# A change to a kernel

A Trainium2 kernel in raw Bass. Each change is traced through the code before it is run; then its result is given, and at the end why.

## The inputs

From the reference program:

~~~python
kernel_name = 'mk_flamingo_gated_d1_seqx_r8_1b50e6'
~~~

The reference program's inputs, by name, type and shape:

~~~text
x: float32 [32, 64, 256]
ctx_2048: float32 [32, 64, 256]
mask_BxSx4224_bf0: bool [32, 64, 528]
g_xattn: float32 [1]
g_ffn: float32 [1]
L0_xattn_wq: float32 [256, 256]
L0_xattn_wk: float32 [256, 256]
L0_xattn_wv: float32 [256, 256]
L0_xattn_wo: float32 [256, 256]
L0_ffn_gate_w: float32 [8, 256]
L0_ffn_expert_fc1: float32 [8, 176, 256]
L0_ffn_expert_fc2: float32 [8, 176, 256]
L0_ffn_expert_proj: float32 [8, 256, 176]
L0_ffn_shared_fc1: float32 [704, 256]
L0_ffn_shared_fc2: float32 [704, 256]
L0_ffn_shared_proj: float32 [256, 704]
L0_ffn_shared_gate_w: float32 [1, 256]
~~~

## The kernel

This version passes the check below. Parts that the changes do not touch are left out, as marked.

~~~python
from contextlib import ExitStack
import concourse.bass as bass
from concourse import mybir
P = 128
N_TOK, D = 2048, 256
KD = D // P
SEQ = 64
CH = 512
N_CH = N_TOK // CH
TPC = CH // P
N_T = N_TOK // P
N_E, TOP = 8, 2
# ... lines 13 to 16 left out
F_S = 704
S_FULL = F_S // P
# ... lines 19 to 29 stand in the diff
SW_W = SFC_W + S_BLK * D
SW_PIECE = SW_W // N_CH
EFC_W = N_E * KD * 2 * F_E
EPJ_W = N_E * 2 * D
E_PER_CH = 5
E_PIECES = 2 * E_PER_CH
E_PIECE = 973
EW_W = E_PIECES * E_PIECE
assert EW_W >= EFC_W + EPJ_W and SW_PIECE * N_CH == SW_W
C_ID = 0
C_HALF = C_ID + P
C_EPS = C_HALF + TPC
# ... lines 42 to 51 stand in the diff
U32 = mybir.dt.uint32
I32 = mybir.dt.int32
ALU = mybir.AluOpType
ACT = mybir.ActivationFunctionType
AX_X = mybir.AxisListType.X
def ds(start, size):
    return slice(start, start + size) if isinstance(start, int) else bass.ds(start, size)
# ... lines 59 to 62 left out
def build(nc, x, ctx_t, wa, sw, ew, rw, gates, consts, rconsts, out):
    with ExitStack() as stack:
        def sb(name, shape, dt):
            return stack.enter_context(nc.sbuf_tensor(name, shape, dt))
        def sem(name):
# ... lines 68 to 74 stand in the diff
        out_c = out.rearrange("(c j p) d -> c p j d", j=TPC, p=P)
        EW = [sb(f"ew_{s}", [P, EW_W], F32R) for s in ("hi", "lo")]
        SW = [sb(f"sw_{s}", [P, SW_W], F32R) for s in ("hi", "lo")]
        XT = [sb(f"xt_{s}", [P, N_CH, KD, CH], F32R) for s in ("hi", "lo")]
# ... lines 79 to 93 left out
        XN = sb("xn2_all", [P, N_T, ROW], F32)
        ST = sb("weight_stage", [P, 2, 1024], F32)
        STF = ST[:].rearrange("p r n -> p (r n)")[:, 0:SW_PIECE]
        WK = sb("work", [P, 6400], F32)
        C = sb("consts_sb", [P, C_W], F32)
        RWF = sb("router_f", [P, KD, RW_COLS], F32)
        G = sb("gates_sb", [P, 2], F32)
        TG = sb("tanh_gates", [P, 2], F32)
# ... lines 102 to 112 stand in the diff
        STH = WK[:, 0:1024].rearrange("p (r n) -> p r n", r=2)
        SHF = WK[:, 1024:2048].rearrange("p (r n) -> p r n", r=2)
        SX2 = WK[:, 2048:3072].rearrange("p (j n) -> p j n", j=TPC)
        EY = WK[:, 3072:4096].rearrange("p (r n) -> p r n", r=4)
        EX = WK[:, 4096:4096 + 4 * ROW].rearrange("p (r n) -> p r n", r=4)
# ... lines 118 to 120 left out
        XNR = XN[:, :, 0:D]
        PAY = sb("payload", [P, TOP, N_T, 2], F32)
        IX = sb("dest_of_slot", [P, SLOT_TILES], U32)
        WS = sb("weight_of_slot", [P, SLOT_TILES], F32)
        st1 = sb("ln1_stats", [P, TPC, 6], F32)
# ... lines 126 to 128 left out
        mv2 = sb("ln2_mean_var", [P, TPC, 2], F32)
        rs2 = sb("ln2_rstd", [P, TPC], F32)
        nmx = sb("neg_max", [P, 2], F32)
# ... lines 132 to 150 stand in the diff
        d_zl = [sem(f"d_zload{c}") for c in range(N_CH)]
        g_pay, g_c1, e_ix = map(sem, ("g_payload", "g_c1", "e_ix"))
        zeroed, tanh_g, rw_hi, rw_lo = map(sem, ("zeroed", "tanh_g", "rw_hi", "rw_lo"))
        wa_hi, wa_lo, sw_hi, sw_lo, ew_hi, ew_lo = map(
            sem, ("wa_hi", "wa_lo", "sw_hi", "sw_lo", "ew_hi", "ew_lo"))
        p_vo, a_wvo, v_wvo = map(sem, ("p_wvo", "a_wvo", "v_wvo"))
        p_xt, p_qk, p_v, p_sc, p_pt, p_av, p_x2t, p_rt, p_lg = map(
            sem, ("p_xt", "p_qk", "p_v", "p_sc", "p_pt", "p_av", "p_x2t", "p_rt", "p_lg"))
        a_xt, a_ct, a_qk, a_v, a_exp, a_pt, a_x2t, a_lg = map(
            sem, ("a_xt", "a_ct", "a_qk", "a_v", "a_exp", "a_pt", "a_x2t", "a_lg"))
        v_st1, v_mv1, v_xn, v_xt, v_qk, v_v, v_mx, v_pt = map(
            sem, ("v_st1", "v_mv1", "v_xn", "v_xt", "v_qk", "v_v", "v_mx", "v_pt"))
# ... lines 163 to 169 stand in the diff
        e_xh, e_th, e_hh, e_y = map(sem, ("e_xh", "e_th", "e_hh", "e_y"))
        e_xl, e_h, e_hl = map(sem, ("e_xl", "e_h", "e_hl"))
        v_c2 = sem("v_c2")
        block = stack.enter_context(nc.Block())
        LAST = N_CH - 1
# ... lines 175 to 182 left out
        def at_least(eng, semaphore, n):
            if n > 0:
                eng.wait_ge(semaphore, n)
        @block.sync
        def _(sp):
            sp.dma_start(XA, x[0]).then_inc(d_x, 16)
            for i in range(2):
                sp.dma_start(ST[:, i, :], wa[:, i * 1024:(i + 1) * 1024]).then_inc(d_wa[i], 16)
            sp.dma_start(CR, ctx_t[0]).then_inc(d_ct, 16)
            sp.dma_start(XB, x[0]).then_inc(d_xb, 16)
            sp.dma_start(RC, rconsts).then_inc(d_rc, 16)
            for c in range(N_CH):
                if c == 0:
                    sp.wait_ge(wa_hi, 4)
# ... lines 197 to 222 stand in the diff
            sp.wait_ge(d_x2, 16 * N_CH)
            def load_residual(s):
                sp.wait_ge(d_z, 16 * s)
                sp.dma_start(SX2, x2_d[s]).then_inc(d_sx2, 16)
# ... lines 227 to 230 left out
            for n in range(E_PIECES):
# ... lines 232 to 250 stand in the diff
            sp.wait_ge(d_z, 16 * PRE)
            for c in range(PRE):
                sp.dma_start(XNR[:, c * TPC:(c + 1) * TPC, :], z_d[c]).then_inc(d_zl[c], 16)
            def e_step(s, u, m):
# ... lines 255 to 261 stand in the diff
                sp.wait_ge(d_ey[r], 16 * len(range(r, SLOT_TILES, 4)))
            for c in range(N_CH):
                for i in range(TOP):
                    sp.dma_start(Y2[i][:, c * TPC:(c + 1) * TPC, :], y2_t[i, c]).then_inc(d_y[i][c], 16)
            for c in range(LAST):
                sp.wait_ge(v_c2, c + 1)
                sp.dma_start(out_c[c], XNR[:, c * TPC:(c + 1) * TPC, :]).then_inc(d_out, 16)
# ... lines 269 to 273 left out
        def _(pe):
# ... lines 275 to 281 left out
            def transposed(src, p, done):
                for j in (2 * p, 2 * p + 1):
                    for k in range(KD):
                        o = k * 2 * P + (j % 2) * P
                        last = nc.tensor.transpose(B[p][:, o:o + P], src[:, j, k * P:(k + 1) * P], ident)
                last.then_inc(done, 1)
# ... lines 288 to 291 left out
            def scores(c, j):
                waits = [(0, a_exp, ring(4 * c, j))]
# ... lines 294 to 299 left out
            def values(c, j):
                waits = [(0, v_v, 4 * c + j - 1)] if j >= 2 else [(0, v_qk, 4 * c + 3 + j)]
# ... lines 302 to 314 left out
            def attend(c, j):
                waits = [(0, a_pt, 4 * c + j + 1), (0, v_x2, 4 * c + j - 1),
                         (1, v_v, 4 * c + j + 1), (2, v_pt, 4 * c + j + 1)]
                if j < 2 and c > 0:
                    waits = waits + [(0, a_lg, c) if j == 0 else (0, v_lg, c)]
                last = chain(B[6 + j % 2][:, 0:D],
                             [(PT[a][:, j % 2, x, :], VO[b][:, j, x, :]) for x in range(2) for a, b in THREE], waits)
                last.then_inc(p_av, 1)
            def second_norm(c):
                pe.wait_ge(v_pt, 4 * c + 4)
                for p in range(2):
# ... lines 326 to 332 stand in the diff
                             [(RW[a][:, k, :], XT[b][:, c, k, :]) for k in range(KD) for a, b in THREE], waits)
                last.then_inc(p_rt, 1)
            def logits(c):
                pe.wait_ge(a_lg, c + 1)
                for j in range(TPC):
# ... lines 338 to 343 stand in the diff
                             [(WA[a][:, 2, k, m * P:(m + 1) * P], WA[b][:, 3, k, :]) for k in range(KD) for a, b in THREE],
# ... lines 345 to 349 left out
            for c in range(N_CH):
                for i in range(4):
                    w, m = i // 2, i % 2
                    waits = [(0, v_qk, 4 * c + i - 1)] if i >= 2 else [(0, v_v, 4 * c)]
                    if i == 0:
                        waits += [(0, a_xt, 2 * c + 2), (1, v_xt, 2 * c + 2)]
                        if c == 0:
                            waits += [(0, wa_hi, 4), (2, wa_lo, 4)]
                    last = chain(B[2 + i % 2][:],
                                 [(WA[a][:, w, k, m * P:(m + 1) * P], XNT[b][:, k, :]) for k in range(KD) for a, b in THREE],
                                 waits)
# ... lines 361 to 366 stand in the diff
                scores(c, 0)
# ... lines 368 to 410 left out
            pe.wait_ge(sw_hi, N_CH)
# ... lines 412 to 430 stand in the diff
                    if n >= 2:
# ... lines 432 to 436 left out
            pe.wait_ge(v_z, 4 * PRE)
# ... lines 438 to 490 left out
        def _(act):
# ... lines 492 to 529 left out
            def second_norm(c):
                for p in range(2):
                    act.wait_ge(p_x2t, 2 * c + p + 1)
# ... lines 533 to 537 left out
                copy(LGT, B[6][0:N_E + 1, :]).then_inc(a_lg, 1)
# ... lines 539 to 544 stand in the diff
                for p in range(2):
# ... lines 546 to 554 left out
                for i in range(4):
                    act.wait_ge(p_qk, 4 * c + i + 1)
                    if i < 2:
                        copy(QT[0][:, i, :], B[2 + i % 2][:], scale=D ** -0.5).then_inc(a_qk, 1)
                    else:
# ... lines 560 to 566 stand in the diff
                probs_hi(c, 0)
                if c > 0:
                    logits(c - 1)
# ... lines 570 to 575 stand in the diff
                v_hi(c, 3)
# ... lines 577 to 585 stand in the diff
                at_least(act, v_h, 6 * s + j - 1)
                nc.scalar.activation(STH[0:rows, j % 2, :], B[pair(s, j)][0:rows, :], ACT.Silu).then_inc(a_th, 1)
                act.wait_ge(v_h, 6 * s + j + 1)
                at_least(act, p_pj, 6 * s + j - 1)
                copy(SH[0][0:rows, j % 2, :], SHF[0:rows, j % 2, :]).then_inc(a_hh, 1)
                if piece:
                    n = s * E_PER_CH + j - 1
                    act.wait_ge(d_ew[n % 2], 16 * (n // 2) + 16)
                    copy(EW[0][:, n * E_PIECE:(n + 1) * E_PIECE], ST[:, n % 2, 0:E_PIECE]).then_inc(ew_hi, 1)
# ... lines 595 to 627 left out
        def _(dve):
            def sub(dst, src, hi):
                return nc.vector.tensor_tensor(dst, src, hi.bitcast(F32), ALU.subtract)
            def ln1_stats(c):
                dve.wait_ge(d_x, c * 16 + 16)
                for j in range(TPC):
                    last = nc.vector.bn_stats(st1[:, j, :], XA[:, j, :])
                last.then_inc(v_st1, 1)
                dve.wait_ge(v_st1, c + 1)
                for j in range(TPC):
                    last = nc.vector.bn_aggr(mv1[:, j, :], st1[:, j, :])
                last.then_inc(v_mv1, 1)
            def ln1_apply(c):
                dve.wait_ge(g_rs1, c + 1)
                for j in range(TPC):
                    nc.vector.tensor_scalar(XA[:, j, :], XA[:, j, :], mv1[:, j, 0:1], rs1[:, j:j + 1],
                                            ALU.subtract, ALU.mult).then_inc(v_xn, 1)
# ... lines 645 to 658 left out
            def residual(c, j):
# ... lines 660 to 665 left out
                nc.vector.scalar_tensor_tensor(out=XB[:, j, :], in0=B[6 + j % 2][:, 0:D],
                                               scalar=rden[:, j:j + 1], in1=XB[:, j, :],
                                               op0=ALU.mult, op1=ALU.add).then_inc(v_x2, 1)
                dve.wait_ge(v_x2, 4 * c + j + 1)
                nc.vector.bn_stats(st2[:, j, :], XB[:, j, :]).then_inc(v_st2, 1)
            def aggregate(c, p):
                dve.wait_ge(v_st2, 4 * c + 2 * p + 2)
                for j in (2 * p, 2 * p + 1):
                    last = nc.vector.bn_aggr(mv2[:, j, :], st2[:, j, :])
# ... lines 675 to 685 stand in the diff
                    dve.wait_ge(a_x2t, 2 * c + p + 1)
                    sub(XT[1][:, c, :, p * 2 * P:(p + 1) * 2 * P], B[p][:].rearrange("p (k n) -> p k n", k=KD),
                        XT[0][:, c, :, p * 2 * P:(p + 1) * 2 * P]).then_inc(v_x2t, 1)
            def logits(c):
# ... lines 690 to 700 stand in the diff
            for n, w in enumerate((2, 3, 0, 1)):
                dve.wait_ge(wa_hi, n + 1)
                src = ST[:, w // 2, (w % 2) * KD * D:(w % 2 + 1) * KD * D].rearrange("p (k n) -> p k n", k=KD)
                if w == 3:
                    nc.vector.scalar_tensor_tensor(out=WA[1][:, w, :, :], in0=src, scalar=TG[:, 0:1],
                                                   in1=WA[0][:, w, :, :].bitcast(F32),
                                                   op0=ALU.mult, op1=ALU.subtract).then_inc(wa_lo, 1)
# ... lines 708 to 710 left out
            for c in range(N_CH):
                for p in range(2):
                    dve.wait_ge(a_xt, 2 * c + p + 1)
                    sub(XNT[1][:, :, p * 2 * P:(p + 1) * 2 * P], B[p][:].rearrange("p (k n) -> p k n", k=KD),
# ... lines 715 to 720 stand in the diff
                    dve.wait_ge(rw_hi, 1)
# ... lines 722 to 733 left out
                if c > 0:
# ... lines 735 to 753 stand in the diff
                residual(c, 1)
# ... lines 755 to 757 left out
                residual(c, 3)
# ... lines 759 to 835 stand in the diff
                t = slice(c * TPC, (c + 1) * TPC)
                nc.vector.tensor_tensor(XNR[:, t, :], XNR[:, t, :], Y2[1][:, t, :], ALU.add).then_inc(v_c2, 1)
            def s_block(s, j):
                rows = P if j < S_FULL else S_REST
                h2 = B[pair(s, j) + 1][0:rows, :] if j < S_FULL else B[pair(s, j)][S_REST:2 * S_REST, :]
                dve.wait_ge(a_th, 6 * s + j + 1)
                at_least(dve, v_hl, 6 * s + j - 1)
                nc.vector.tensor_tensor(SHF[0:rows, j % 2, :], STH[0:rows, j % 2, :], h2, ALU.mult).then_inc(v_h, 1)
                dve.wait_ge(a_hh, 6 * s + j + 1)
                sub(SH[1][0:rows, j % 2, :], SHF[0:rows, j % 2, :], SH[0][0:rows, j % 2, :]).then_inc(v_hl, 1)
# ... lines 846 to 849 left out
            def s_sums(s):
# ... lines 851 to 855 left out
                else:
                    dve.wait_ge(v_c2, N_CH)
                for t in range(TPC):
                    T = s * TPC + t
# ... lines 860 to 874 stand in the diff
                        expert_weights(s * E_PER_CH + j - 1)
            s_sums(PRE - 1)
# ... lines 877 to 910 left out
        def _(pool):
# ... lines 912 to 915 left out
            def rstd1(c):
                pool.wait_ge(v_mv1, c + 1)
                pool.wait_ge(v_xn, 4 * c)
                rstd(mv1, rs1, 0, TPC, g_var1, g_rs1, c + 1)
            def rstd2(c, p):
                pool.wait_ge(v_mv2, 2 * c + p + 1)
                pool.wait_ge(v_xn2, 4 * c)
                rstd(mv2, rs2, 2 * p, 2 * p + 2, g_var2, g_rs2, 2 * c + p + 1)
            def cached_lo(c):
                pool.wait_ge(a_ct, c + 1)
                for k in range(KD):
                    last = nc.gpsimd.tensor_tensor(KC[1][:, k, :, OLD, :], CR[:, k, :].rearrange("p (j n) -> p j n", j=TPC),
# ... lines 928 to 958 stand in the diff
                nc.gpsimd.indirect_dma_start(out=y2_d, out_offset=bass.IndirectOffsetOnAxis(ap=IX[:, n:n + 1], axis=0),
                                             in_=EY[:, n % 4, :], in_offset=None).then_inc(d_ey[n % 4], 16)
            for c in range(N_CH):
                t = slice(c * TPC, (c + 1) * TPC)
                pool.wait_ge(d_zl[c], 16)
                pool.wait_ge(d_y[0][c], 16)
# ... lines 965 to 973 stand in the diff
def layout(inputs):
    import numpy as np
    a = {k: np.asarray(v) for k, v in inputs.items()}
# ... lines 977 to 1001 left out
    ew = np.zeros((P, EW_W), f)
# ... lines 1003 to 1008 left out
    consts[:, C_ID:C_ID + P] = np.eye(P)
    consts[:, C_HALF:C_EPS] = -0.5
    consts[:, C_EPS:C_TOK] = EPS
# ... lines 1012 to 1022 stand in the diff
    import concourse.bacc as bacc
# ... lines 1024 to 1032 left out
~~~

## The check

Each version is built for the chip and then run in the instruction-level simulator with its race detector on. The run must end, and the outputs must be finite and agree with the reference within bounds. A version can fail by a data race, a semaphore race, a deadlock, NaN or inf, wrong values, a read of memory that it has not written, or a refusal by the build. The simulator fills memory that was never written with NaN and refuses most reads of bytes that still belong to an earlier tile. The race detector takes semaphore waits and drains, with what follows from them, as order. Queue order serves between TensorE's matmuls and transposes, except in the row-tile case below; on another engine it does not order a compute instruction's write after an earlier compute instruction's read, whatever the distance. It also counts as data races, when nothing orders them, two engines on one PSUM bank and 32-partition quadrant, reads included; two matmuls from different row tiles of one tiling mode into one bank and quadrant; and two Pool instructions in which different Q7 cores both read or both write the same 16 partitions, the cores being counted from each operand's start partition. A wait on an engine's compute instruction covers its earlier compute instructions. Most reads of SBUF or PSUM bytes last written under another tensor's name are refused, padding included.

## Change 1, to the kernel above

~~~diff
--- before.py
+++ after.py
@@ -19,11 +19,13 @@
 S_REST = F_S - S_FULL * P
 S_BLK = S_FULL + 1
 EPS = 1e-5
-PRE = 3
+PRE = 2
 ROW = 272
 PAD = 1e6
 SLOT_TILES = (N_TOK * TOP + N_E * (P - 1)) // P
 SLOTS = SLOT_TILES * P
+CAP = N_TOK + P
+VOID = N_E * CAP
 WA_W = 4 * KD * D
 SFC_BLKS = 2 * S_FULL + 1
 SFC_W = KD * SFC_BLKS * P
@@ -42,10 +44,15 @@
 C_TOK = C_EPS + TPC
 C_DUM = C_TOK + TOP * N_T
 C_W = C_DUM + SLOT_TILES
-R_IOTA, R_THR, R_SCAN = 0, N_E * N_T, 2 * N_E * N_T
-R_TRI = 3 * N_E * N_T
+R_IOTA = 0
+R_THR = R_IOTA + N_E * TPC
+R_SCAN = R_THR + N_E * N_T
+R_ONES = R_SCAN + N_E * (TPC + 1)
+R_BASE = R_ONES + N_E
+R_TRI = R_BASE + N_E
 R_TILE = R_TRI + 2 * P
-R_W = R_TILE + SLOT_TILES * N_E
+R_ROW = R_TILE + SLOT_TILES * N_E
+R_W = R_ROW + SLOT_TILES
 RW_COLS = 72
 F32 = mybir.dt.float32
 F32R = mybir.dt.float32r
@@ -68,7 +75,7 @@
             return stack.enter_context(nc.semaphore(name))
         x2_d = nc.dram_tensor("x2_d", [N_CH, P, TPC, D], F32, kind="Internal").ap()
         z_d = nc.dram_tensor("z_d", [N_CH, P, TPC, D], F32, kind="Internal").ap()
-        xs_d = nc.dram_tensor("xs_d", [SLOTS, ROW], F32, kind="Internal").ap()
+        xs_d = nc.dram_tensor("xs_d", [VOID + P, ROW], F32, kind="Internal").ap()
         y2_d = nc.dram_tensor("y2_d", [TOP * N_TOK + SLOTS, D], F32, kind="Internal").ap()
         y2_t = y2_d[0:TOP * N_TOK, :].rearrange("(i c j p) d -> i c p j d", i=TOP, c=N_CH, j=TPC)
         out_t = out.rearrange("(t p) d -> t p d", p=P)
@@ -102,11 +109,13 @@
         XA = WK[:, 0:1024].rearrange("p (j n) -> p j n", j=TPC)
         XB = WK[:, 1024:2048].rearrange("p (j n) -> p j n", j=TPC)
         CR = WK[:, 2048:3072].rearrange("p (k n) -> p k n", k=KD)
-        X2N = WK[:, 3072:4096].rearrange("p (j n) -> p j n", j=TPC)
         LGT = WK[0:N_E + 1, 4096:4608]
         PR = WK[:, 4608:5120].rearrange("p (r x s n) -> p r x s n", r=2, x=2, s=2)
-        rt = WK[:, 4096:4864].rearrange("p (i n) -> p i n", i=6)
-        M = WK[:, 4864:5120].rearrange("p (i n) -> p i n", i=TOP)
+        RT = WK[:, 3072:3072 + 9 * N_E * TPC].rearrange("p (i n) -> p i n", i=9)
+        SX = WK[:, 3360:3360 + N_E * (TPC + 1)].rearrange("p (e j) -> p e j", e=N_E)
+        CUM = WK[:, 3400:3400 + N_E * (TPC + 1)].rearrange("p (e j) -> p e j", e=N_E)
+        RS = WK[:, 3440:3504].rearrange("p (i n) -> p i n", i=8)
+        ROWS = WK[0:1, 3504:4096]
         RC = WK[:, 5120:5120 + R_W]
         V8 = WK[:, 6072:6200].rearrange("p (t e) -> p t e", e=N_E)
         I8 = WK[:, 6200:6328].bitcast(U32).rearrange("p (t e) -> p t e", e=N_E)
@@ -132,19 +141,24 @@
         den = sb("softmax_sum", [P, TPC], F32)
         rden = sb("softmax_scale", [P, TPC], F32)
         LG = sb("logits", [P, N_T, N_E + 1], F32)
-        rsm = sb("route_small", [P, 8, N_T], F32)
+        PADROW = sb("pad_row", [P, ROW], F32)
         POS = sb("slot_of_pair", [P, TOP, N_T], U32)
         GS = sb("shared_gate", [P, N_T], F32)
         EIDF = sb("expert_of_tile_f", [1, SLOT_TILES + 1], F32)
         EID = sb("expert_of_tile", [1, SLOT_TILES + 1], I32)
-        ECMP = ST[0:1, 1, 0:SLOT_TILES * N_E]
+        ROF = sb("row_of_tile_f", [1, SLOT_TILES + 1], F32)
+        ROFI = sb("row_of_tile", [1, SLOT_TILES + 1], I32)
+        ENDI = sb("end_of_expert", [1, N_E], I32)
+        MASK = WK[0:1, 4096:4096 + SLOT_TILES * N_E].rearrange("p (i e) -> p i e", e=N_E)
+        PROD = WK[0:1, 4608:4608 + SLOT_TILES * N_E].rearrange("p (i e) -> p i e", e=N_E)
         B = [stack.enter_context(nc.psum_tensor(f"bank{i}", [P, 512], F32)) for i in range(8)]
         ident = C[:, C_ID:C_ID + P]
         d_const, d_rw, d_x, d_xb, d_ct, d_rc = map(sem, ("d_const", "d_rw", "d_x", "d_xb", "d_ct", "d_rc"))
-        d_sw, d_x2, d_xn = map(sem, ("d_sw", "d_x2", "d_xn"))
+        d_sw, d_x2 = map(sem, ("d_sw", "d_x2"))
         d_wa, d_ew = ([sem(f"d_{n}{i}") for i in range(2)] for n in ("wa", "ew"))
         d_zero, d_sx2, d_z, d_out = map(sem, ("d_zero", "d_sx2", "d_z", "d_out"))
-        d_sc = [sem(f"d_scatter{h}") for h in range(2)]
+        d_sc = [sem(f"d_scatter{c}") for c in range(N_CH)]
+        d_pad = sem("d_pad")
         d_ex = [sem(f"d_ex{i}") for i in range(4)]
         d_ey = [sem(f"d_ey{i}") for i in range(4)]
         d_y = [[sem(f"d_y{i}_{c}") for c in range(N_CH)] for i in range(TOP)]
@@ -163,7 +177,8 @@
         v_rd, v_x2, v_st2, v_mv2, v_xn2, v_x2t, v_lg = map(
             sem, ("v_rd", "v_x2", "v_st2", "v_mv2", "v_xn2", "v_x2t", "v_lg"))
         g_var1, g_rs1, g_var2, g_rs2, g_ct = map(sem, ("g_var1", "g_rs1", "g_var2", "g_rs2", "g_ct"))
-        v_r, a_r, p_r, v_pos, v_eid = map(sem, ("v_route", "a_route", "p_route", "v_pos", "v_eid"))
+        v_r, v_sh, a_r, a_gs, v_oh, p_r, v_pos, v_eid = map(
+            sem, ("v_route", "v_shift", "a_route", "a_gate", "v_onehot", "p_route", "v_pos", "v_eid"))
         p_fc, p_pj, a_th, a_hh, v_h, v_hl, v_z = map(
             sem, ("p_fc", "p_pj", "a_th", "a_hh", "v_h", "v_hl", "v_z"))
         e_xx, e_fc, e_hx, e_pj = map(sem, ("e_xx", "e_fc", "e_hx", "e_pj"))
@@ -197,26 +212,23 @@
                     sp.wait_ge(wa_lo, 4)
                     sp.dma_start(STF, sw[:, 0:SW_PIECE]).then_inc(d_sw, 16)
                     sp.wait_ge(zeroed, 1)
-                    sp.dma_start(xs_d.rearrange("(n p) d -> p n d", p=P),
-                                 XN[:, N_T - 1:N_T, :].broadcast_to([P, SLOT_TILES, ROW])).then_inc(d_zero, 16)
+                    sp.dma_start(xs_d[VOID:VOID + P, :], PADROW[:]).then_inc(d_zero, 16)
                 if c < LAST:
                     sp.wait_ge(p_xt, 2 * c + 2)
                     sp.dma_start(XA, x[c + 1]).then_inc(d_x, 16)
                     sp.wait_ge(a_ct, c + 1)
                     sp.wait_ge(g_ct, c + 1)
                     sp.dma_start(CR, ctx_t[c + 1]).then_inc(d_ct, 16)
-                sp.wait_ge(v_x2, 4 * c + 4)
-                sp.dma_start(x2_d[c], XB).then_inc(d_x2, 16)
-                sp.wait_ge(v_xn2, 4 * c + 4)
-                if c == LAST:
-                    sp.wait_ge(d_zero, 16)
-                sp.dma_start(XNR[:, c * TPC:(c + 1) * TPC, :], X2N).then_inc(d_xn, 16)
                 if c < LAST:
-                    sp.wait_ge(d_x2, 16 * c + 16)
-                    sp.dma_start(XB, x[c + 1]).then_inc(d_xb, 16)
                     sp.wait_ge(sw_hi, c + 1)
                     sp.wait_ge(sw_lo, c + 1)
                     sp.dma_start(STF, sw[:, (c + 1) * SW_PIECE:(c + 2) * SW_PIECE]).then_inc(d_sw, 16)
+                sp.wait_ge(v_x2, 4 * c + 4)
+                sp.dma_start(x2_d[c], XB).then_inc(d_x2, 16)
+                if c < LAST:
+                    sp.wait_ge(d_x2, 16 * c + 16)
+                    sp.wait_ge(v_xn2, 4 * c + 4)
+                    sp.dma_start(XB, x[c + 1]).then_inc(d_xb, 16)
             sp.wait_ge(sw_hi, N_CH)
             sp.wait_ge(sw_lo, N_CH)
             sp.wait_ge(p_v, N_T)
@@ -232,19 +244,31 @@
                 if n >= 2:
                     sp.wait_ge(ew_hi, n - 1)
                     sp.wait_ge(ew_lo, n - 1)
-                elif n == 1:
+                sp.dma_start(ST[:, n % 2, 0:E_PIECE], ew[:, n * E_PIECE:(n + 1) * E_PIECE]).then_inc(d_ew[n % 2], 16)
+                if n == 5:
                     sp.wait_ge(v_eid, 1)
-                sp.dma_start(ST[:, n % 2, 0:E_PIECE], ew[:, n * E_PIECE:(n + 1) * E_PIECE]).then_inc(d_ew[n % 2], 16)
+                    end = sp.alloc_register("end_of_expert")
+                    for e in range(N_E):
+                        sp.reg_load(end, ENDI[0:1, e:e + 1])
+                        row = sp.snap(end, min_val=0, max_val=VOID - P)
+                        sp.dma_start(xs_d[bass.ds(row, P), :], PADROW[:]).then_inc(d_pad, 16)
                 if n == E_PER_CH + 1:
                     store_sums(0)
                     load_residual(1)
             for c in range(1, PRE - 1):
                 store_sums(c)
                 load_residual(c + 1)
-            for h in range(2):
-                sp.wait_ge(d_sc[h], 16 * N_T)
+            for c in range(N_CH):
+                sp.wait_ge(d_sc[c], 16 * TOP * TPC)
+            sp.wait_ge(d_pad, 16 * N_E)
+            sp.wait_ge(d_zero, 16)
+            first = sp.alloc_register("row_of_tile")
+            def load_tile(i):
+                sp.reg_load(first, ROFI[0:1, i:i + 1])
+                row = sp.snap(first, min_val=0, max_val=VOID)
+                sp.dma_start(EX[:, i % 4, :], xs_d[bass.ds(row, P), :]).then_inc(d_ex[i % 4], 16)
             for i in range(4):
-                sp.dma_start(EX[:, i, :], xs_d[i * P:(i + 1) * P, :]).then_inc(d_ex[i], 16)
+                load_tile(i)
             store_sums(PRE - 1)
             for c in range(PRE, N_CH):
                 sp.dma_start(XNR[:, c * TPC:(c + 1) * TPC, :], x2_d[c]).then_inc(d_zl[c], 16)
@@ -255,7 +279,7 @@
                 if s + 4 < SLOT_TILES:
                     sp.wait_ge(e_xx, s + 1)
                     sp.wait_ge(e_ix, s + 1)
-                    sp.dma_start(EX[:, u, :], xs_d[ds((s + 4) * P, P), :]).then_inc(d_ex[u], 16)
+                    load_tile(s + 4)
             e_steps(e_step)
             sp.wait_ge(e_y, SLOT_TILES)
             for r in range(4):
@@ -326,7 +350,7 @@
                     pe.wait_ge(v_xn2, 4 * c + 2 * p + 2)
                     if c < LAST:
                         pe.wait_ge(v_xt, 2 * (c + 1) + p + 1)
-                    transposed(X2N, p, p_x2t)
+                    transposed(XN[:, c * TPC:(c + 1) * TPC, :], p, p_x2t)
             def router(c):
                 waits = [(0, v_x2t, 2 * c + 2), (0, rw_lo, 1), (0, v_x2, 4 * c + 4)]
                 last = chain(B[6][0:RW_COLS, :],
@@ -338,6 +362,18 @@
                     last = nc.tensor.transpose(B[7][:, j * 16:j * 16 + N_E + 1], LGT[:, j * P:(j + 1) * P],
                                                ident[0:N_E + 1, 0:N_E + 1])
                 last.then_inc(p_lg, 1)
+            def route(c):
+                pe.wait_ge(v_oh, c + 1)
+                pe.wait_ge(d_rc, 16)
+                if c > 0:
+                    pe.wait_ge(v_pos, c)
+                nc.tensor.matmul(B[7][:, D:D + N_E * TPC], RC[:, R_TRI:R_TRI + P], SX[:, :, 1:TPC + 1], start=True, stop=False)
+                last = nc.tensor.matmul(B[7][:, D:D + N_E * TPC], RC[:, R_TRI + P:R_TRI + 2 * P], CUM[:, :, 0:TPC],
+                                        start=False, stop=True)
+                if c == LAST:
+                    last = nc.tensor.matmul(B[7][:, D + P:D + P + N_E], RC[:, R_TRI + P:R_TRI + 2 * P], CUM[:, :, TPC],
+                                            start=True, stop=True)
+                last.then_inc(p_r, 1)
             pe.wait_ge(wa_hi, 2)
             for m in range(KD):
                 last = chain(B[4][:, m * D:(m + 1) * D],
@@ -361,6 +397,8 @@
                     last.then_inc(p_qk, 1)
                 if c > 0:
                     second_norm(c - 1)
+                    if c > 1:
+                        route(c - 2)
                 elif c == 0:
                     pe.wait_ge(v_wvo, 1)
                     pe.wait_ge(a_wvo, 1)
@@ -412,19 +450,13 @@
             pe.wait_ge(sw_lo, N_CH)
             pe.wait_ge(v_v, 4 * N_CH)
             fc(0, 0)
+            route(LAST - 1)
             second_norm(LAST)
             router(LAST)
             logits(LAST)
             fc(0, 1)
             fc(0, 2)
-            pe.wait_ge(v_lg, N_CH)
-            pe.wait_ge(d_rc, 16)
-            pe.wait_ge(v_r, R_MASK)
-            for i in range(2):
-                last = nc.tensor.matmul(B[7][:, i * P:(i + 1) * P], RC[:, R_TRI + i * P:R_TRI + (i + 1) * P], rt[:, 4, :],
-                                        start=True, stop=True)
-            last.then_inc(p_r, 1)
-            pe.wait_ge(v_r, R_READ)
+            route(LAST)
             def blocks(s0, s1, ahead):
                 order = [(s, j) for s in range(s0, s1) for j in range(S_BLK)]
                 for n in range(ahead, len(order) + 2):
@@ -539,6 +571,9 @@
             def shared_hi(c):
                 act.wait_ge(d_sw, 16 * c + 16)
                 copy(SW[0][:, c * SW_PIECE:(c + 1) * SW_PIECE], STF).then_inc(sw_hi, 1)
+            def route_exp(c):
+                act.wait_ge(v_sh, c + 1)
+                nc.scalar.activation(RT[:, 1, :], RT[:, 0, :], ACT.Exp).then_inc(a_r, 1)
             cached_hi(0)
             for c in range(N_CH):
                 act.wait_ge(p_qk, 4 * c)
@@ -560,7 +595,6 @@
                         copy(KC[0][:, i - 2, :, NEW, :], B[2 + i % 2][:].rearrange("p (j n) -> p j n", j=TPC)).then_inc(a_qk, 1)
                 if c > 0:
                     second_norm(c - 1)
-                shared_hi(c)
                 exps(c, 0)
                 exps(c, 1)
                 v_hi(c, 0)
@@ -570,6 +604,9 @@
                 exps(c, 2)
                 v_hi(c, 1)
                 probs_hi(c, 1)
+                if c > 0:
+                    route_exp(c - 1)
+                shared_hi(c)
                 exps(c, 3)
                 v_hi(c, 2)
                 probs_hi(c, 2)
@@ -577,9 +614,9 @@
                 probs_hi(c, 3)
             second_norm(LAST)
             logits(LAST)
-            act.wait_ge(v_r, R_SHIFT)
-            nc.scalar.activation(rt[:, 1, :], rt[:, 0, :], ACT.Exp).then_inc(a_r, 1)
-            nc.scalar.activation(GS[:], LG[:, :, N_E], ACT.Tanh, scale=0.5).then_inc(a_r, 1)
+            route_exp(LAST)
+            act.wait_ge(v_lg, N_CH)
+            nc.scalar.activation(GS[:], LG[:, :, N_E], ACT.Tanh, scale=0.5).then_inc(a_gs, 1)
             def s_block(s, j, piece):
                 rows = P if j < S_FULL else S_REST
                 act.wait_ge(p_fc, 6 * s + j + 1)
@@ -675,11 +712,8 @@
                 last.then_inc(v_mv2, 1)
             def ln2_apply(c, p):
                 dve.wait_ge(g_rs2, 2 * c + p + 1)
-                if p == 0:
-                    dve.wait_ge(p_x2t, 2 * c)
-                    dve.wait_ge(d_xn, 16 * c)
                 for j in (2 * p, 2 * p + 1):
-                    nc.vector.tensor_scalar(X2N[:, j, :], XB[:, j, :], mv2[:, j, 0:1], rs2[:, j:j + 1],
+                    nc.vector.tensor_scalar(XNR[:, c * TPC + j, :], XB[:, j, :], mv2[:, j, 0:1], rs2[:, j:j + 1],
                                             ALU.subtract, ALU.mult).then_inc(v_xn2, 1)
             def second_norm(c):
                 for p in range(2):
@@ -690,11 +724,94 @@
                 dve.wait_ge(p_lg, c + 1)
                 nc.vector.tensor_copy(LG[:, c * TPC:(c + 1) * TPC, :],
                                       B[7][:, 0:TPC * 16].rearrange("p (j n) -> p j n", j=TPC)[:, :, 0:N_E + 1]).then_inc(v_lg, 1)
+            steps = [0]
+            def step(ins):
+                steps[0] += 1
+                ins.then_inc(v_r, 1)
+                dve.wait_ge(v_r, steps[0])
+            NB = N_E * TPC
+            def te(i):
+                return RT[:, i, :].rearrange("p (t e) -> p t e", e=N_E)
+            def et(i):
+                return RT[:, i, :].rearrange("p (e t) -> p e t", e=N_E)
+            def over_e(col):
+                return col.unsqueeze(2).broadcast_to([P, TPC, N_E])
+            def constants(at, n):
+                return RC[:, at:at + N_E * n].rearrange("p (e t) -> p e t", e=N_E)
+            def shifted(c):
+                t = slice(c * TPC, (c + 1) * TPC)
+                dve.wait_ge(v_lg, c + 1)
+                step(nc.vector.reduce_max(RS[:, 0, 0:TPC], LG[:, t, 0:N_E], AX_X))
+                nc.vector.tensor_tensor(te(0), LG[:, t, 0:N_E], over_e(RS[:, 0, 0:TPC]), ALU.subtract).then_inc(v_sh, 1)
+            def two_best(c):
+                dve.wait_ge(a_r, c + 1)
+                step(nc.vector.reduce_sum(RS[:, 1, 0:TPC], te(1), AX_X))
+                step(nc.vector.reciprocal(RS[:, 2, 0:TPC], RS[:, 1, 0:TPC]))
+                step(nc.vector.tensor_tensor(te(2), te(1), over_e(RS[:, 2, 0:TPC]), ALU.mult))
+                for j in range(TPC):
+                    ins = nc.vector.max(V8[:, c * TPC + j, :], te(2)[:, j, :])
+                step(ins)
+                for j in range(TPC):
+                    ins = nc.vector.max_index(I8[:, c * TPC + j, :], V8[:, c * TPC + j, :], te(2)[:, j, :])
+                step(ins)
+                best = RS[:, 3, :].rearrange("p (i t) -> p i t", i=TOP)
+                step(nc.vector.tensor_copy(best, I8[:, c * TPC:(c + 1) * TPC, 0:TOP].rearrange("p t i -> p i t")))
+                if c == 0:
+                    dve.wait_ge(d_rc, 16)
+                for i in range(TOP):
+                    step(nc.vector.tensor_tensor(et(3 + i), constants(R_IOTA, TPC),
+                                                 best[:, i, :].unsqueeze(1).broadcast_to([P, N_E, TPC]), ALU.is_equal))
+                step(nc.vector.tensor_tensor(SX[:, :, 1:TPC + 1], et(3), et(4), ALU.add))
+                nc.vector.tensor_tensor_scan(out=CUM.rearrange("p e j -> p (e j)"), data0=RC[:, R_SCAN:R_SCAN + N_E * (TPC + 1)],
+                                             data1=SX.rearrange("p e j -> p (e j)"), initial=0.0, op0=ALU.mult, op1=ALU.add)\
+                    .then_inc(v_oh, 1)
+            def slots(c):
+                dve.wait_ge(p_r, c + 1)
+                at = B[7][:, D:D + NB].rearrange("p (e t) -> p e t", e=N_E)
+                best = RS[:, 3, :].rearrange("p (i t) -> p i t", i=TOP)
+                inside = RS[:, 4, :].rearrange("p (i t) -> p i t", i=TOP)
+                t = slice(c * TPC, (c + 1) * TPC)
+                for i in range(TOP):
+                    step(nc.vector.tensor_tensor(et(5 + i), et(3 + i), at, ALU.mult))
+                    step(nc.vector.reduce_sum(inside[:, i, :], et(5 + i).rearrange("p e t -> p t e"), AX_X))
+                step(nc.vector.tensor_scalar(PAY[:, :, t, 1].rearrange("p i t -> p t i"), V8[:, t, 0:TOP], TG[:, 1:2], None, ALU.mult))
+                step(nc.vector.scalar_tensor_tensor(out=POS[:, :, t], in0=best, scalar=float(CAP), in1=inside,
+                                                    op0=ALU.mult, op1=ALU.add))
+                nc.vector.tensor_copy(SX[:, :, 0], CUM[:, :, TPC]).then_inc(v_pos, 1)
+            def tile_table():
+                n, cum, coef, end = (RS[0:1, i, :] for i in (5, 6, 7, 0))
+                count = B[7][0:1, D + P:D + P + N_E]
+                over = et(7)[0:1, :, :]
+                step(nc.vector.tensor_tensor(end, count, RC[0:1, R_BASE:R_BASE + N_E], ALU.add))
+                step(nc.vector.tensor_copy(ENDI[:], end))
+                big = ROWS[:, 0:N_E * N_T].rearrange("p (e t) -> p e t", e=N_E)
+                step(nc.vector.tensor_tensor(big, count.unsqueeze(2).broadcast_to([1, N_E, N_T]),
+                                             RC[0:1, R_THR:R_THR + N_E * N_T].rearrange("p (e t) -> p e t", e=N_E), ALU.is_gt))
+                step(nc.vector.reduce_sum(n, big, AX_X))
+                step(nc.vector.tensor_tensor_scan(out=cum, data0=RC[0:1, R_ONES:R_ONES + N_E], data1=n, initial=0.0,
+                                                  op0=ALU.mult, op1=ALU.add))
+                step(nc.vector.tensor_scalar(coef, n, -float(P), float(CAP), ALU.mult, ALU.add))
+                step(nc.vector.memset(coef[:, N_E - 1:N_E], PAD))
+                step(nc.vector.tensor_tensor(MASK, cum.unsqueeze(1).broadcast_to([1, SLOT_TILES, N_E]),
+                                             RC[0:1, R_TILE:R_TILE + SLOT_TILES * N_E].rearrange("p (i e) -> p i e", e=N_E),
+                                             ALU.is_le))
+                step(nc.vector.reduce_sum(EIDF[:, 0:SLOT_TILES], MASK, AX_X))
+                step(nc.vector.tensor_scalar(EIDF[:, 0:SLOT_TILES], EIDF[:, 0:SLOT_TILES], float(N_E - 1), None, ALU.min))
+                step(nc.vector.tensor_copy(EID[:, 0:SLOT_TILES], EIDF[:, 0:SLOT_TILES]))
+                step(nc.vector.tensor_tensor(PROD, MASK, coef.unsqueeze(1).broadcast_to([1, SLOT_TILES, N_E]), ALU.mult))
+                step(nc.vector.reduce_sum(ROF[:, 0:SLOT_TILES], PROD, AX_X))
+                step(nc.vector.tensor_tensor(ROF[:, 0:SLOT_TILES], ROF[:, 0:SLOT_TILES], RC[0:1, R_ROW:R_ROW + SLOT_TILES], ALU.add))
+                step(nc.vector.tensor_scalar(ROF[:, 0:SLOT_TILES], ROF[:, 0:SLOT_TILES], float(VOID), None, ALU.min))
+                nc.vector.tensor_copy(ROFI[:, 0:SLOT_TILES], ROF[:, 0:SLOT_TILES]).then_inc(v_eid, 1)
+                dve.wait_ge(a_gs, 1)
+                step(nc.vector.tensor_scalar(GS[:], GS[:], 1.0, 0.5, ALU.add, ALU.mult))
+                step(nc.vector.tensor_scalar(GS[:], GS[:], TG[:, 1:2], None, ALU.mult))
             ln1_stats(0)
-            nc.vector.memset(XN[:, N_T - 1, 0:D], 0.0)
-            nc.vector.memset(XN[:, N_T - 1, D:D + 1], PAD)
-            nc.vector.memset(XN[:, N_T - 1, D + 1:ROW], 0.0)
-            nc.vector.memset(XN[:, 0:N_T - 1, D:ROW], 0.0).then_inc(zeroed, 1)
+            nc.vector.memset(PADROW[:, 0:D], 0.0)
+            nc.vector.memset(PADROW[:, D:D + 1], PAD)
+            nc.vector.memset(PADROW[:, D + 1:ROW], 0.0).then_inc(zeroed, 1)
+            nc.vector.memset(XN[:, :, D:ROW], 0.0)
+            nc.vector.memset(SX, 0.0)
             dve.wait_ge(d_const, 16)
             nc.vector.tensor_copy(PAY[:, :, :, 0], C[:, C_TOK:C_TOK + TOP * N_T].rearrange("p (i t) -> p i t", i=TOP))
             nc.vector.memset(WK[:, 4608:5120], 0.0).then_inc(zeroed, 1)
@@ -715,6 +832,8 @@
                         XNT[0][:, :, p * 2 * P:(p + 1) * 2 * P]).then_inc(v_xt, 1)
                     if p == 0 and c > 0:
                         ln2_apply(c - 1, 0)
+                if c > 1:
+                    two_best(c - 2)
                 if c == 0:
                     dve.wait_ge(a_wvo, 1)
                     sub(WVO[1], B[4][:].rearrange("p (k n) -> p k n", k=KD), WVO[0]).then_inc(v_wvo, 1)
@@ -735,19 +854,23 @@
                     second_norm(c - 1)
                 row_max(c, 0)
                 row_max(c, 1)
+                if c < LAST:
+                    ln1_stats(c + 1)
                 v_lo(c, 0)
                 probs_lo(c, 0)
+                if c < LAST:
+                    ln1_apply(c + 1)
                 if c > 0:
                     logits(c - 1)
                 row_max(c, 2)
+                if c > 0:
+                    shifted(c - 1)
+                if c > 1:
+                    slots(c - 2)
                 v_lo(c, 1)
-                if c < LAST:
-                    ln1_stats(c + 1)
                 probs_lo(c, 1)
                 row_max(c, 3)
                 v_lo(c, 2)
-                if c < LAST:
-                    ln1_apply(c + 1)
                 probs_lo(c, 2)
                 residual(c, 0)
                 v_lo(c, 3)
@@ -759,77 +882,11 @@
                 aggregate(c, 1)
             ln2_apply(LAST, 0)
             ln2_apply(LAST, 1)
+            two_best(LAST - 1)
+            slots(LAST - 1)
             second_norm(LAST)
             logits(LAST)
-            steps = [0]
-            def step(ins):
-                steps[0] += 1
-                ins.then_inc(v_r, 1)
-                dve.wait_ge(v_r, steps[0])
-            def te(i):
-                return rt[:, i, :].rearrange("p (t e) -> p t e", e=N_E)
-            def et(i):
-                return rt[:, i, :].rearrange("p (e t) -> p e t", e=N_E)
-            def over_e(col):
-                return col.unsqueeze(2).broadcast_to([P, N_T, N_E])
-            def constants(at):
-                return RC[:, at:at + N_E * N_T].rearrange("p (e t) -> p e t", e=N_E)
-            def top_two():
-                dve.wait_ge(v_lg, N_CH)
-                dve.wait_ge(d_rc, 16)
-                step(nc.vector.reduce_max(rsm[:, 0, :], LG[:, :, 0:N_E], AX_X))
-                step(nc.vector.tensor_tensor(te(0), LG[:, :, 0:N_E], over_e(rsm[:, 0, :]), ALU.subtract))
-                assert steps[0] == R_SHIFT
-                dve.wait_ge(a_r, 1)
-                step(nc.vector.reduce_sum(rsm[:, 1, :], te(1), AX_X))
-                step(nc.vector.reciprocal(rsm[:, 2, :], rsm[:, 1, :]))
-                step(nc.vector.tensor_tensor(te(0), te(1), over_e(rsm[:, 2, :]), ALU.mult))
-                for t in range(N_T):
-                    ins = nc.vector.max(V8[:, t, :], te(0)[:, t, :])
-                step(ins)
-                for t in range(N_T):
-                    ins = nc.vector.max_index(I8[:, t, :], V8[:, t, :], te(0)[:, t, :])
-                step(ins)
-                step(nc.vector.tensor_copy(rsm[:, 3:3 + TOP, :], I8[:, :, 0:TOP].rearrange("p t i -> p i t")))
-                s_block(0, 0)
-                for i in range(TOP):
-                    step(nc.vector.tensor_tensor(M[:, i, :].rearrange("p (e t) -> p e t", e=N_E), constants(R_IOTA),
-                                                 rsm[:, 3 + i, :].unsqueeze(1).broadcast_to([P, N_E, N_T]), ALU.is_equal))
-                step(nc.vector.tensor_tensor(rt[:, 4, :], M[:, 0, :], M[:, 1, :], ALU.add))
-                assert steps[0] == R_MASK
-                dve.wait_ge(p_r, 1)
-                step(nc.vector.tensor_copy(rt[:, 2:4, :].rearrange("p i n -> p (i n)"), B[7][:, 0:2 * P]))
-                assert steps[0] == R_READ
-            def slots():
-                step(nc.vector.tensor_tensor_scan(out=rt[:, 1, :], data0=RC[:, R_SCAN:R_SCAN + N_E * N_T], data1=rt[:, 3, :],
-                                                  initial=0.0, op0=ALU.mult, op1=ALU.add))
-                step(nc.vector.tensor_tensor(rt[:, 2, :], rt[:, 2, :], rt[:, 1, :], ALU.add))
-                step(nc.vector.tensor_tensor(rt[:, 2, :], rt[:, 2, :], rt[:, 3, :], ALU.subtract))
-                step(nc.vector.tensor_tensor(et(3), et(1)[:, :, N_T - 1:N_T].broadcast_to([P, N_E, N_T]),
-                                             constants(R_THR), ALU.is_gt))
-                step(nc.vector.reduce_sum(rsm[:, 5, 0:N_E], et(3), AX_X))
-                step(nc.vector.tensor_tensor_scan(out=rsm[:, 6, 0:N_E], data0=RC[:, R_SCAN + 1:R_SCAN + 1 + N_E],
-                                                  data1=rsm[:, 5, 0:N_E], initial=0.0, op0=ALU.mult, op1=ALU.add))
-                step(nc.vector.tensor_tensor(rsm[:, 7, 0:N_E], rsm[:, 6, 0:N_E], rsm[:, 5, 0:N_E], ALU.subtract))
-                step(nc.vector.tensor_scalar(rsm[:, 7, 0:N_E], rsm[:, 7, 0:N_E], float(P), None, ALU.mult))
-                step(nc.vector.tensor_tensor(et(2), et(2), rsm[:, 7, 0:N_E].unsqueeze(2).broadcast_to([P, N_E, N_T]), ALU.add))
-                for i in range(TOP):
-                    step(nc.vector.tensor_tensor(rt[:, 3, :], M[:, i, :], rt[:, 2, :], ALU.mult))
-                    step(nc.vector.reduce_sum(rsm[:, 3 + i, :], et(3).rearrange("p e t -> p t e"), AX_X))
-                nc.vector.tensor_scalar(PAY[:, :, :, 1].rearrange("p i t -> p t i"), V8[:, :, 0:TOP], TG[:, 1:2], None, ALU.mult)
-                nc.vector.tensor_copy(POS[:], rsm[:, 3:3 + TOP, :]).then_inc(v_pos, 1)
-            def tile_experts():
-                per_tile = ECMP.rearrange("p (i e) -> p i e", e=N_E)
-                dve.wait_ge(sw_hi, N_CH)
-                dve.wait_ge(sw_lo, N_CH)
-                step(nc.vector.tensor_tensor(per_tile, rsm[0:1, 6, 0:N_E].unsqueeze(1).broadcast_to([1, SLOT_TILES, N_E]),
-                                             RC[0:1, R_TILE:R_W].rearrange("p (i e) -> p i e", e=N_E), ALU.is_le))
-                step(nc.vector.reduce_sum(EIDF[:, 0:SLOT_TILES], per_tile, AX_X))
-                step(nc.vector.tensor_scalar(EIDF[:, 0:SLOT_TILES], EIDF[:, 0:SLOT_TILES], float(N_E - 1), None, ALU.min))
-                nc.vector.tensor_copy(EID[:, 0:SLOT_TILES], EIDF[:, 0:SLOT_TILES]).then_inc(v_eid, 1)
-                dve.wait_ge(a_r, 2)
-                step(nc.vector.tensor_scalar(GS[:], GS[:], 1.0, 0.5, ALU.add, ALU.mult))
-                step(nc.vector.tensor_scalar(GS[:], GS[:], TG[:, 1:2], None, ALU.mult))
+            shifted(LAST)
             def combine(c):
                 dve.wait_ge(g_c1, c + 1)
                 dve.wait_ge(d_y[1][c], 16)
@@ -860,15 +917,14 @@
                     z = SX2[:, t, :] if s < PRE else XNR[:, T, :]
                     nc.vector.scalar_tensor_tensor(out=z, in0=B[4 + t][:, 0:D], scalar=GS[:, T:T + 1],
                                                    in1=z, op0=ALU.mult, op1=ALU.add).then_inc(v_z, 1)
-            top_two()
             for s in range(PRE):
                 for j in range(S_BLK):
-                    if (s, j) != (0, 0):
-                        s_block(s, j)
+                    s_block(s, j)
+                    if (s, j) == (0, 0):
+                        two_best(LAST)
                     if (s, j) == (0, 1):
-                        slots()
-                    if (s, j) == (0, 2):
-                        tile_experts()
+                        slots(LAST)
+                        tile_table()
                     if s > 0 and j == 0:
                         s_sums(s - 1)
                     if s < 2 and j > 0:
@@ -928,31 +984,35 @@
                                                    KC[0][:, k, :, OLD, :].bitcast(F32), ALU.subtract)
                 last.then_inc(g_ct, 1)
             pool.wait_ge(d_const, 16)
+            def scatter(c, i):
+                t = slice(c * TPC, (c + 1) * TPC)
+                pool.wait_ge(v_pos, c + 1)
+                at_least(pool, d_sc[c], 16 * TPC * i)
+                nc.gpsimd.tensor_tensor(XN[:, t, D:D + 2], PAY[:, i, t, :], XN[:, t, D + 2:D + 4], ALU.add).then_inc(g_pay, 1)
+                paid[0] += 1
+                pool.wait_ge(g_pay, paid[0])
+                for n in range(c * TPC, (c + 1) * TPC):
+                    nc.gpsimd.indirect_dma_start(out=xs_d, out_offset=bass.IndirectOffsetOnAxis(ap=POS[:, i, n:n + 1], axis=0),
+                                                 in_=XN[:, n, :], in_offset=None).then_inc(d_sc[c], 16)
+            paid = [0]
             rstd1(0)
-            cached_lo(0)
             for c in range(N_CH):
+                cached_lo(c)
+                if c > 2:
+                    scatter(c - 3, 1)
+                if c < LAST:
+                    rstd1(c + 1)
+                if c > 1:
+                    scatter(c - 2, 0)
                 pool.wait_ge(sw_hi, c + 1)
                 nc.gpsimd.tensor_tensor(SW[1][:, c * SW_PIECE:(c + 1) * SW_PIECE], STF,
                                         SW[0][:, c * SW_PIECE:(c + 1) * SW_PIECE].bitcast(F32), ALU.subtract).then_inc(sw_lo, 1)
-                if c < LAST:
-                    rstd1(c + 1)
                 rstd2(c, 0)
                 rstd2(c, 1)
-                if c < LAST:
-                    cached_lo(c + 1)
-            pool.wait_ge(v_pos, 1)
-            pool.wait_ge(d_zero, 16)
-            pool.wait_ge(d_xn, 16 * N_CH)
-            HALF = N_T // 2
-            for i in range(TOP):
-                for h in range(2):
-                    t = slice(h * HALF, (h + 1) * HALF)
-                    at_least(pool, d_sc[h], 16 * HALF * i)
-                    nc.gpsimd.tensor_tensor(XN[:, t, D:D + 2], PAY[:, i, t, :], XN[:, t, D + 2:D + 4], ALU.add).then_inc(g_pay, 1)
-                    pool.wait_ge(g_pay, 2 * i + h + 1)
-                    for n in range(h * HALF, (h + 1) * HALF):
-                        nc.gpsimd.indirect_dma_start(out=xs_d, out_offset=bass.IndirectOffsetOnAxis(ap=POS[:, i, n:n + 1], axis=0),
-                                                     in_=XN[:, n, :], in_offset=None).then_inc(d_sc[h], 16)
+            scatter(LAST - 2, 1)
+            for c in (LAST - 1, LAST):
+                for i in range(TOP):
+                    scatter(c, i)
             for n in range(SLOT_TILES):
                 pool.wait_ge(e_ix, n + 1)
                 pool.wait_ge(e_y, n + 1)
@@ -965,9 +1025,6 @@
                 if PRE <= c < LAST:
                     pool.wait_ge(v_z, 4 * c + 4)
                 nc.gpsimd.tensor_tensor(XNR[:, t, :], XNR[:, t, :], Y2[0][:, t, :], ALU.add).then_inc(g_c1, 1)
-R_SHIFT = 2
-R_MASK = R_SHIFT + 3 + 2 + 1 + TOP + 1
-R_READ = R_MASK + 1
 def own_keys(bank, b):
     rows = bank[b * SEQ:(b + 1) * SEQ, 0:2 * P]
     return rows.rearrange("p (x s n) -> p x s n", x=2, s=2)[:, :, b, :]
@@ -1012,11 +1069,13 @@
     consts[:, C_TOK:C_DUM] = np.arange(TOP * N_T)[None, :] * P + np.arange(P)[:, None]
     consts[:, C_DUM:] = TOP * N_TOK + np.arange(SLOT_TILES)[None, :] * P + np.arange(P)[:, None]
     rconsts = np.ones((P, R_W), f)
-    rconsts[:, R_IOTA:R_THR] = np.repeat(np.arange(N_E), N_T)
+    rconsts[:, R_IOTA:R_THR] = np.repeat(np.arange(N_E), TPC)
     rconsts[:, R_THR:R_SCAN] = np.tile(np.arange(N_T) * P, N_E)
-    rconsts[:, R_SCAN:R_TRI] = np.tile(np.arange(N_T) > 0, N_E)
+    rconsts[:, R_SCAN:R_ONES] = np.tile(np.arange(TPC + 1) > 0, N_E)
+    rconsts[:, R_BASE:R_TRI] = np.arange(N_E) * CAP
     rconsts[:, R_TRI:R_TRI + P] = np.triu(np.ones((P, P)), 1)
-    rconsts[:, R_TILE:] = np.repeat(np.arange(SLOT_TILES), N_E)
+    rconsts[:, R_TILE:R_ROW] = np.repeat(np.arange(SLOT_TILES), N_E)
+    rconsts[:, R_ROW:] = np.arange(SLOT_TILES) * P
     arrays = dict(x=x, ctx_t=ctx_t, wa=wa, sw=sw, ew=ew, rw=rw, gates=gates, consts=consts, rconsts=rconsts)
     return {k: np.ascontiguousarray(v) for k, v in arrays.items()}
 def kernel(**inputs):
~~~

### Trace

1. The diff in order.
 - Constants: PRE 3 to 2, new CAP = 2176 and VOID = 17408. The router constants are re-laid as R_IOTA 0, R_THR 32, R_SCAN 160, R_ONES 200, R_BASE 208, R_TRI 216, R_TILE 472, R_ROW 784, R_W 823.
 - xs_d grows to VOID + P rows.
 - WK views: X2N, rt and M go. RT, SX, CUM, RS, ROWS, MASK and PROD come.
 - New tensors PADROW, ROF, ROFI, ENDI. Semaphores: d_xn goes. v_sh, a_gs, v_oh, d_pad and four d_sc come.
 - SP: pad rows instead of zeroing everything, no X2N copy, STF load moved up, dynamic pad stores and tile loads.
 - PE: second_norm reads XN. Per-chunk route(c) writes B[7]. The tail loses `pe.wait_ge(v_r, R_READ)`.
 - ACT: route_exp per chunk, shared_hi later, GS under a_gs.
 - DVE: shifted, two_best, slots and tile_table replace top_two, slots and tile_experts. ln1_stats and ln1_apply come earlier.
 - Pool: scatter per chunk, interleaved with cached_lo, rstd1 and the SW subtraction.
 - layout: matching constants.

2. Do the WK views collide? RT is 3072:3360, SX 3360:3400, CUM 3400:3440, RS 3440:3504, ROWS 3504:4096. RC is 5120:5943, below V8 at 6072. MASK, 4096:4408, lies on LGT, whose last PE read is behind p_lg before tile_table. PROD, 4608:4920, lies on the finished PR. EX ends at 5184, on RC columns 0:64, but load_tile follows the v_eid wait at n == 5, and v_eid is posted after the last RC read in tile_table. No collision here.

3. Is the rank arithmetic right? SX[e][0] holds the carry and 1..4 the masks. The scan factor is 0 at j = 0 and 1 after it, so CUM[j] = carry + masks 1..j. `RC[:, R_TRI:R_TRI + P]` is strict upper, giving the partitions below. The ones block sums CUM[0:4] over partitions, all earlier tiles. `SX[:, :, 0]` then takes CUM[4]. For c = 0 the carry is the memset zero. For c = 3, CUM[4] gives the final count, in columns 384:392. `start=True` there clears bits only, and the first group is already complete. The values hold.

4. Are the addresses in range? An expert gets at most 2048 pairs. ENDI is at most 2048 + 7*2176 = 17280 = VOID - P. ROF is clamped at 17408, and 17408 + 128 is the size of xs_d. SLOT_TILES = 5112 // 128 = 39, so MASK takes 312 columns. Pad rows start at count and stay within 2176.

5. Do the new waits form a cycle? At c = 2, DVE runs two_best(0), needing a_r 1. ACT posted that in iteration 1, after shifted(0) in DVE iteration 1. PE route(0) needs v_oh 1, posted by two_best(0). DVE slots(0) needs p_r 1, and PE issued that before the scores of chunk 2. Pool scatter(0, 0) needs v_pos 1, posted by slots(0), then does SW piece 2 behind sw_hi 3. SP's `sp.wait_ge(sw_lo, c + 1)` follows its XA load, which ln1_stats(3) needs. XB for chunk c+1 waits for v_xn2 4c+4, from ln2_apply in iteration c+1 before its residuals. No cycle in the printed lines.

6. Are RT and RS reused too early? shifted(c-1) runs between two_best(c-2) and slots(c-2), but writes only RS[0] and RT[0]. slots needs RS[3], RT[3] and RT[4]. route_exp(c-1) writes RT[1], already consumed by two_best(c-2). The one-hots survive.

7. Who orders B[7] inside the loop? route(c-2) waits for v_oh c-1, which on DVE follows residual(c-1, 3), the last reader. slots(c-2) then reads columns 256:288. In between, PE writes logits(c-1) there, and DVE reaches slots only after p_lg c. The next writer is attend(c, 1). Its first matmul waits on `a_pt`, `v_x2` and `v_lg`, and `v_lg` precedes slots. Its v_v 4c+2 wait, from v_lo(c, 1) after slots, guards only matmul 1. values(c, 3) has `(0, v_v, 4 * c + j - 1)` = v_v 4c+2 and would cover it if issued first. Lines 368 to 410 are left out, so this place stays undecided. DVE's order, residual(c, 0) before v_lo(c, 3) before residual(c, 1), suggests that it is.

8. Who orders B[7] in the tail? The old PE did the two route matmuls, then `pe.wait_ge(v_r, R_READ)`, and DVE reached R_READ only after copying B[7] to SBUF. The new PE does fc(0, 1), fc(0, 2), route(LAST), then goes on to the blocks. route(LAST) waits for v_oh 4, d_rc and v_pos 3. None of these covers a later read.
 DVE runs s_block(0, 0), two_best(3) (v_oh 4), s_block(0, 1), then slots(3). slots reads `B[7][:, D:D + NB]` twice, and tile_table reads `B[7][0:1, D + P:D + P + N_E]` in two steps. Only afterwards comes s_block(0, 2).

9. Does PE write B[7] in that window? s_sums reads the shared expert's sums from `B[4 + t][:, 0:D]`, t = 0..3, so the projections accumulate in banks 4 to 7. Projection (0, 0) needs the hidden activations of s_block(0, 0): a_hh 1 and v_hl 1, both obtainable before two_best(3). ACT's SH copy for (0, 2) has `at_least(act, p_pj, 6 * s + j - 1)`, p_pj 1, so projection (0, 0) cannot wait for v_hl 3. An fc(0, 3) issued first would need at most the pair freed by v_h 2, still before slots(3). The projection's body is left out, but it is unchanged: the old v_pos was posted only once, so no unchanged line can ask for v_pos 4, and no new PE line does.

10. Is it a fault when the columns differ? The projection writes 0:256 and slots reads 256:288, so no value is overwritten. The Trainium skill's PSUM page says TensorE writing and VectorE reading one bank and quadrant collide at disjoint columns too, and asks for a guard by bank and quadrant. The check counts it as a data race. DVE still has s_block(0, 1) to do before four reads of the bank, while PE is free after route(LAST), so overlap is likely as well as unordered.

11. Are the xs_d writes ordered? The scatters no longer wait for d_zero, and the pad stores run beside them. The rows are disjoint by the ranks of steps 3 and 4, and all loads wait for d_sc, d_pad and d_zero. A detector that took a scatter's destination as the whole tensor would flag this too. That is only possible, and of the same kind.

12. Is everything written before it is read? XN columns D:ROW are memset on DVE, and Pool reads them after v_pos, which covers that. PADROW is covered by zeroed 1. SX is memset before its first scan. GS waits for a_gs 1. Nothing unwritten is found.

13. Weighing: the arithmetic, ranges and wait cycles hold. The removed R_READ wait has no successor, so projection (0, 0) into bank 7 is unordered against the reads in slots(LAST) and tile_table. The remaining doubt is the hidden body of the projection. The forecast is a PSUM bank race, ahead of the weaker suspicions of steps 7 and 11.

Verdict before the run: it fails with a data race (chance of passing: 13 in 100).

### Result

The version failed with a data race.

~~~text
PsumBankConflict: PSUM bank conflict (core 0): PE WRITE(bank7) and the earlier DVE READ(bank7) both use PSUM bank 7, partitions 0-31, and nothing orders them: the earlier instruction is DVE instruction #182 and engine PE is only synchronized with DVE instructions through #177.
Prior Instruction I-5659 : DVE TensorTensor wait:S[v_route]>=13 out=[dt.float32@work_set+3264:[[6400, 128], [1, 32]]] in=[dt.float32@work_set+3200:[[6400, 128], [1, 32]], dt.float32@bank7_set+256:[[512, 128], [1, 32]]] op=AluOpType.mult  update:S[v_route]++1
Current Instruction I-1194 :  PE Matmult wait:S[v_lg]>=2 out=[dt.float32@bank7_set:[[512, 128], [1, 256]]] in=[dt.float32r@ew_hi_set+7168:[[9730, 128], [1, 256]], dt.float32r@ew_hi_set+8960:[[9730, 128], [1, 128]]] start_tensor_calc=True stop_tensor_calc=False tile_size=(128, 128) tile_position=(0, 0) 
~~~

## Trying a fix

Step 7 left this place undecided: instruction #182 is the i = 1 multiply of slots(0), and the PE write with `wait:S[v_lg]>=2` into bank7 is the first matmul of attend(2, 1). That matmul must wait for v_pos c - 1. Steps 8 and 9 name the same slip at the tail, where a v_r wait must cover both count reads.

~~~diff
--- before.py
+++ after.py
@@ -342,4 +342,6 @@
                 if j < 2 and c > 0:
                     waits = waits + [(0, a_lg, c) if j == 0 else (0, v_lg, c)]
+                if j == 1 and c > 1:
+                    waits = waits + [(0, v_pos, c - 1)]
                 last = chain(B[6 + j % 2][:, 0:D],
                              [(PT[a][:, j % 2, x, :], VO[b][:, j, x, :]) for x in range(2) for a, b in THREE], waits)
@@ -458,4 +460,5 @@
             fc(0, 2)
             route(LAST)
+            pe.wait_ge(v_r, R_READ)
             def blocks(s0, s1, ahead):
                 order = [(s, j) for s in range(s0, s1) for j in range(S_BLK)]
@@ -788,4 +791,5 @@
                 step(nc.vector.tensor_tensor(big, count.unsqueeze(2).broadcast_to([1, N_E, N_T]),
                                              RC[0:1, R_THR:R_THR + N_E * N_T].rearrange("p (e t) -> p e t", e=N_E), ALU.is_gt))
+                assert steps[0] == R_READ
                 step(nc.vector.reduce_sum(n, big, AX_X))
                 step(nc.vector.tensor_tensor_scan(out=cum, data0=RC[0:1, R_ONES:R_ONES + N_E], data1=n, initial=0.0,
@@ -1026,4 +1030,6 @@
                     pool.wait_ge(v_z, 4 * c + 4)
                 nc.gpsimd.tensor_tensor(XNR[:, t, :], XNR[:, t, :], Y2[0][:, t, :], ALU.add).then_inc(g_c1, 1)
+R_ROUTE = 1 + (6 + TOP + 1) + (2 * TOP + 2)
+R_READ = N_CH * R_ROUTE + 3
 def own_keys(bank, b):
     rows = bank[b * SEQ:(b + 1) * SEQ, 0:2 * P]
~~~

v_pos c - 1 is posted after both reads in slots(c - 2) and before v_lo(c, 1), whose result attend(c, 1) needs anyway, so no cycle arises. At the tail, 4 * 16 + 3 = 67 steps end with the last bank 7 read; s_block(0, 1) needs only fc(0, 1), issued earlier. The assert guards the count. The main risk is a second hidden fault, in the scatters, dynamic rows or reused work columns. Chance of passing: 66 in 100.

The patched version passed the check.

The pass confirms that the reported pair is gone. The two waits went in together, so neither is proven alone, and the tail hunk rests on the left-out body of the projection. "needs only fc(0, 1)" is false: ACT passes `p_fc` 1 first, so fc(0, 0) is needed too. The loop wait orders the reported pair, which is what the bank rule asks for. The tail wait stands before all of `blocks`, so it also holds back matmuls into other banks until the last count read. The patched version was not run on a chip.

## Why change 1 failed

The rule that decides is the one on the Trainium skill's PSUM page: engines are kept apart by bank and quadrant, disjoint columns included. Before the change, the last loop read of bank 7 ahead of `attend` was the `logits` copy, which the first matmul's wait covered. The page reports status 1004 and wrong read data for such overlap, so a chip would be harmed when the two meet (not run).

The trace in hindsight. The outcome was reached mainly by another cause: steps 8 to 10 and 13 blamed the tail projection against `slots(LAST)`. The reported pair is the one step 7 had found and left "undecided".

Step 7 is false where DVE's order "suggests that it is" covered. It leaned there on left-out lines 368 to 410. Its remark that v_v 4c+2 "guards only matmul 1" was right in that the first matmul, matmul 0, is left unguarded; the wait holds matmul 1 and all that follows it on PE.

Step 9 rested on an unseen projection body. No run shows the tail fault. It is likely real, and the patched version closes it with a wait at the place where the passing kernel had one. Step 11's doubt is not borne out: the patched version leaves those scatters and stores as they were, and it passed.

To carry over. When a change adds reads of a PSUM bank after the semaphore increment that released it to the next TensorE writer, check that a wait on that writer's first matmul, or an earlier wait on TensorE, covers the new last read wherever the two share a 32-partition quadrant, disjoint columns included; a wait on its second matmul is too late.
